# A change to a kernel

A Trainium2 kernel in Tile for eight cores. Each change is traced through the code before it is run; then its result is given, and at the end why.

## The inputs

From the reference program:

~~~python
kernel_name = 'mk_adaln_ffn_d2_seqx_r8_23f270'
~~~

The reference program's inputs, by name, type and shape, before any split over the cores:

~~~text
x: bfloat16 [2, 512, 128]
cond_1024: bfloat16 [2, 128]
mask_Bx1x1xS_ff0: bfloat16 [2, 1, 1, 512]
L0_cond_c_attn_w: bfloat16 [128, 384]
L0_cond_c_attn_b: bfloat16 [384]
L0_cond_c_proj_w: bfloat16 [128, 128]
L0_cond_c_proj_b: bfloat16 [128]
L0_cond_uk_w: bfloat16 [128, 128]
L0_cond_uk_b: bfloat16 [128]
L0_cond_uv_w: bfloat16 [128, 128]
L0_cond_uv_b: bfloat16 [128]
L0_ffn_expert_tokens: bfloat16 [8, 128]
L0_ffn_W1: bfloat16 [8, 128, 512]
L0_ffn_b1: bfloat16 [8, 512]
L0_ffn_W2: bfloat16 [8, 512, 512]
L0_ffn_b2: bfloat16 [8, 512]
L0_ffn_W3: bfloat16 [8, 512, 128]
L0_ffn_b3: bfloat16 [8, 128]
L1_cond_weight: bfloat16 [1, 128, 128, 1]
L1_ffn_gate_w: bfloat16 [128, 8]
L1_ffn_c_fc: bfloat16 [8, 128, 512]
L1_ffn_fc_bias: bfloat16 [8, 1, 512]
L1_ffn_c_proj: bfloat16 [8, 512, 128]
L1_ffn_proj_bias: bfloat16 [8, 1, 128]
~~~

## The kernel

This version passes the check below. Lines that stand in the diff are not repeated here, as marked.

~~~python
from contextlib import ExitStack
import concourse.bass as bass
import concourse.tile as tile
from concourse import mybir
F32 = mybir.dt.float32
BF = mybir.dt.bfloat16
ALU = mybir.AluOpType
AF = mybir.ActivationFunctionType
AX = mybir.AxisListType
NEG = -30000.0
SQ8 = 8.0 ** 0.5
CAP = 320.0
def input_shard_spec():
    return {
        "x": ("core_a", None, None),
        "cond_1024": ("core_a", None),
        "mask_Bx1x1xS_ff0": ("core_a", None, None, None),
    }
def kernel(tc, ins, outs):
    nc = tc.nc
    pid = nc.vector.partition_id()
# ... lines 22 to 67 stand in the diff
        for e in range(8):
# ... lines 69 to 311 stand in the diff
        mh = T([128, 1], F32, "mh")
        nc.gpsimd.memset(mh[:], -0.5)
        nc.gpsimd.tensor_scalar(out=ssq[:], in0=ssq[:], scalar1=1e-8, scalar2=None, op0=ALU.add)
        dn = T([128, 1], F32, "dn")
        nc.gpsimd.tensor_tensor(out=dn[:], in0=ssq[:], in1=mh[:], op=ALU.pow)
        nc.gpsimd.tensor_scalar(out=wm[:], in0=wm[:], scalar1=dn[:], scalar2=None, op0=ALU.mult)
        wmT_p = pp.tile([128, 128], F32, name="wmT_p", tag="mm", bufs=2)
        nc.tensor.transpose(wmT_p[:], wm[:], idf[:])
        wmT = T([128, 128], F32, "wmT")
# ... lines 321 to 332 stand in the diff
        nc.vector.tensor_copy(out=lg[:], in_=lg_p[:])
        tp1 = T([128, 8], F32, "tp1")
        nc.vector.max(out=tp1[:], in_=lg[:])
        M = T([128, 16], BF, "M")
        nc.vector.tensor_scalar(out=M[:, 0:8], in0=lg[:], scalar1=tp1[:, 0:1], scalar2=None, op0=ALU.is_ge)
        nc.vector.scalar_tensor_tensor(out=M[:, 8:16], in0=lg[:], scalar=tp1[:, 1:2], in1=M[:, 0:8],
                                       op0=ALU.is_ge, op1=ALU.subtract)
        G = T([128, 8, 16], BF, "G")
        with tc.collective(replica_groups=[list(range(8))], shared_outs=[G[:]], sems=1) as cc:
# ... lines 342 to 347 stand in the diff
        nc.scalar.activation(out=th[:], in_=dv[:], func=AF.Tanh, scale=0.5)
        pr = T([128, 2], F32, "pr")
        nc.vector.tensor_scalar(out=pr[:, 0:1], in0=th[:], scalar1=-0.5, scalar2=0.5, op0=ALU.mult, op1=ALU.add)
        nc.vector.tensor_scalar(out=pr[:, 1:2], in0=th[:], scalar1=0.5, scalar2=0.5, op0=ALU.mult, op1=ALU.add)
        A = T([128, 16], F32, "A")
# ... lines 353 to 361 stand in the diff
        nc.tensor.matmul(r_p[:], lhsT=ustr[:], rhs=PRE[:, :, 4:5, :].to_broadcast([128, 2, 4, 16]), start=True, stop=False)
        nc.tensor.matmul(r_p[:], lhsT=idb[:], rhs=PRE[:, :, 0:4, :], start=False, stop=False)
        nc.tensor.matmul(r_p[:, 1], lhsT=onesb[:], rhs=PRE[:, 0:1, 4, :].to_broadcast([128, 4, 16]), start=False, stop=False)
        for b in range(2):
            nc.tensor.matmul(r_p[:, :, :, 8:16].rearrange("p b j f -> p (b j) f"), lhsT=onesb[:],
                             rhs=PRE[:, b:b + 1, 4, 0:8].to_broadcast([128, 8, 8]), start=False, stop=b == 1)
        R = T([128, 8, 16], F32, "R")
        nc.vector.tensor_copy(out=R[:], in_=r_p.rearrange("p b j f -> p (b j) f"))
        Wt = T([128, 16], F32, "Wt")
        nc.vector.scalar_tensor_tensor(out=Wt[:], in0=R[:, bass.ds(pid, 1)].rearrange("p o f -> p (o f)"), scalar=CAP,
# ... lines 372 to 391 stand in the diff
            inc = cc.remote_dma_broadcast_einops(ev[:], fin[:], remote_sem=recv, repeat="R p f -> S p R f")
            cc.wait_inc(recv, inc, acquire=[ev[:]])
        nc.sync.dma_start(out=outs[0].rearrange("b (i j) d -> i b (j d)", j=4),
                          in_=ev.rearrange("p (b j) d -> p b (j d)", b=2))
~~~

## The check

Each version is built for the chip and then run in the instruction-level simulator with its race detector on. The run must end, and the outputs must be finite and agree with the reference within bounds. A version can fail by a data race, a semaphore race, a deadlock, NaN or inf, wrong values, a read of memory that it has not written, or a refusal by the build. The simulator fills memory that was never written with NaN and refuses most reads of bytes that still belong to an earlier tile. Tile gives a tile its slot at its first write; tiles of one tag take their slots in the order in which the code first writes them, while other ready work may be reordered; a deadlock over slots is found when the kernel is built. The race detector takes semaphore waits and drains, with what follows from them, as order. Queue order serves between TensorE's matmuls and transposes, except in the row-tile case below; on another engine it does not order a compute instruction's write after an earlier compute instruction's read, whatever the distance. It also counts as data races, when nothing orders them, two engines on one PSUM bank and 32-partition quadrant, reads included; two matmuls from different row tiles of one tiling mode into one bank and quadrant; and two Pool instructions in which different Q7 cores both read or both write the same 16 partitions, the cores being counted from each operand's start partition. A wait on an engine's compute instruction covers its earlier compute instructions. Most reads of SBUF or PSUM bytes last written under another tensor's name are refused, padding included.

## Change 1, to the kernel above

~~~diff
--- before.py
+++ after.py
@@ -22,46 +22,85 @@
     jj = pid % 4
     with tc.sbuf_pool(name="c", bufs=1) as cp, tc.sbuf_pool(name="w", bufs=3) as wp, \
             ExitStack() as stack:
-        pp = stack.enter_context(tc.psum_pool(name="ps", bufs=1))
+        pp = stack.enter_context(tc.psum_pool(name="ps", bufs=1, reuse_waits="tile"))
         def T(shape, dt, name):
             return cp.tile(shape, dt, name=name)
         x_sb = T([128, 4, 128], BF, "x_sb")
         nc.sync.dma_start(out=x_sb[:], in_=ins["x"][0].rearrange("(k p) d -> p k d", p=128))
         wa = T([128, 384], BF, "wa")
         nc.scalar.dma_start(out=wa[:], in_=ins["L0_cond_c_attn_w"][:, :])
-        rows = T([1, 1280], BF, "rows")
+        rows = T([1, 1408], BF, "rows")
         ba = rows[:, 0:384]
+        img = rows[:, 384:512]
+        ukb = rows[:, 512:640]
+        uvb = rows[:, 640:768]
+        pbr = rows[:, 768:896]
+        mrow = rows[:, 896:1408]
         nc.sync.dma_start(out=ba, in_=ins["L0_cond_c_attn_b"][:].unsqueeze(0))
-        img = rows[:, 384:512]
-        nc.scalar.dma_start(out=img, in_=ins["cond_1024"][:, :])
-        ukb = rows[:, 512:640]
-        nc.sync.dma_start(out=ukb, in_=ins["L0_cond_uk_b"][:].unsqueeze(0))
-        uvb = rows[:, 640:768]
-        nc.scalar.dma_start(out=uvb, in_=ins["L0_cond_uv_b"][:].unsqueeze(0))
-        pbr = rows[:, 768:896]
-        nc.sync.dma_start(out=pbr, in_=ins["L0_cond_c_proj_b"][:].unsqueeze(0))
-        kaug = T([2, 512], BF, "kaug")
-        nc.vector.memset(kaug[:], 1.0)
-        nc.scalar.dma_start(out=kaug[1:2, :], in_=ins["mask_Bx1x1xS_ff0"][0, 0])
+        nc.scalar.dma_start(out=mrow, in_=ins["mask_Bx1x1xS_ff0"][0, 0])
+        nc.sync.dma_start(out=img, in_=ins["cond_1024"][:, :])
         uk = T([128, 2, 128], BF, "uk")
-        nc.sync.dma_start(out=uk[:, 0], in_=ins["L0_cond_uk_w"][:, :])
-        nc.scalar.dma_start(out=uk[:, 1], in_=ins["L0_cond_uv_w"][:, :])
-        wpj = T([128, 128], BF, "wpj")
-        nc.sync.dma_start(out=wpj[:], in_=ins["L0_cond_c_proj_w"][:, :])
-        et = T([8, 128], BF, "et")
-        nc.scalar.dma_start(out=et[:], in_=ins["L0_ffn_expert_tokens"][:, :])
-        b3 = T([8, 128], BF, "b3")
-        nc.sync.dma_start(out=b3[:], in_=ins["L0_ffn_b3"][:, :])
+        nc.scalar.dma_start(out=uk[:, 0], in_=ins["L0_cond_uk_w"][:, :])
+        nc.sync.dma_start(out=uk[:, 1], in_=ins["L0_cond_uv_w"][:, :])
+        nc.scalar.dma_start(out=ukb, in_=ins["L0_cond_uk_b"][:].unsqueeze(0))
+        nc.sync.dma_start(out=uvb, in_=ins["L0_cond_uv_b"][:].unsqueeze(0))
+        idb = T([128, 128], BF, "idb")
+        onesb = T([128, 128], BF, "onesb")
+        zer = T([128, 128], BF, "zer")
+        nc.vector.memset(onesb[:], 1.0)
+        nc.gpsimd.affine_select(out=idb[:], in_=onesb[:], pattern=[[-1, 128]], compare_op=ALU.is_equal,
+                                fill=0.0, base=0, channel_multiplier=1)
+        wqp = T([128, 4, 32], BF, "wqp")
+        wkp = T([128, 4, 32], BF, "wkp")
+        arow = T([1, 4, 128], BF, "arow")
+        ukp = T([128, 4, 32], BF, "ukp")
+        uvp = T([128, 4, 9], BF, "uvp")
+        uvr = T([1, 4, 9], BF, "uvr")
+        nc.vector.memset(wqp[:], 0.0)
+        nc.vector.memset(wkp[:], 0.0)
+        nc.vector.memset(arow[:], 0.0)
+        ar4 = arow.rearrange("o t (a r) -> o t a r", a=4)
+        nc.vector.memset(ar4[:, 0, :, 9:10], 1.0)
+        nc.vector.memset(ar4[:, 1:3, :, 0:1], -1.0)
+        nc.vector.memset(ar4[:, 3, :, 9:10], SQ8)
+        nc.vector.memset(ukp[:], 0.0)
+        nc.vector.memset(uvp[:], 0.0)
+        nc.vector.memset(uvr[:], 1.0)
+        warm = T([1, 8], F32, "warm")
+        nc.vector.memset(warm[:], 0.0)
+        nc.scalar.activation(out=warm[:], in_=warm[:], func=AF.Exp)
+        nc.gpsimd.memset(zer[:], 0.0)
+        tri = T([128, 128], BF, "tri")
+        nc.gpsimd.affine_select(out=tri[:], in_=zer[:], pattern=[[-1, 128]], compare_op=ALU.is_ge,
+                                fill=NEG, base=0, channel_multiplier=1)
+        bm = T([128, 4], BF, "bm")
+        nc.gpsimd.memset(bm[:], 0.0)
+        for a in range(4):
+            nc.gpsimd.memset(bm[32 * a:32 * a + 32, a:a + 1], 1.0)
+        bdv = T([4, 4, 9], BF, "bdv")
+        nc.gpsimd.affine_select(out=bdv[:], in_=onesb[0:4, 0:36].rearrange("p (a d) -> p a d", a=4),
+                                pattern=[[-1, 4], [0, 9]], compare_op=ALU.is_equal, fill=0.0, base=0,
+                                channel_multiplier=1)
+        msel = T([128, 4, 4, 32], BF, "msel")
+        nc.gpsimd.memset(msel[:], 0.0)
+        Va = T([128, 4, 4, 9], BF, "Va")
+        nc.gpsimd.memset(Va[:], 1.0)
+        idf = T([128, 128], F32, "idf")
+        nc.gpsimd.tensor_copy(out=idf[:], in_=idb[:])
+        cst = T([32, 2, 8], F32, "cst")
+        nc.gpsimd.memset(cst[:], 0.0)
+        nc.gpsimd.memset(cst[:, 0, 4:8], 1.0)
+        nc.gpsimd.memset(cst[:, 1, 0:4], 1.0)
+        ustr = T([128, 128], BF, "ustr")
+        nc.gpsimd.affine_select(out=ustr[:], in_=onesb[:], pattern=[[1, 128]], compare_op=ALU.is_gt,
+                                fill=0.0, base=0, channel_multiplier=-1)
+        wpu = T([128, 2, 128], BF, "wpu")
+        for d in range(2):
+            nc.sync.dma_start(out=wpu[64 * d:64 * d + 64], in_=ins["L0_cond_c_proj_w"].rearrange("(u q) m -> q u m", u=2))
         ball = T([24, 512], BF, "ball")
-        nc.scalar.dma_start(out=ball[0:8, :], in_=ins["L0_ffn_b1"][:, :])
-        nc.sync.dma_start(out=ball[8:16, :], in_=ins["L0_ffn_b2"][:, :])
-        nc.scalar.dma_start(out=ball[16:24, :], in_=ins["L1_ffn_fc_bias"][:, 0, :])
-        w1c = T([128, 128], BF, "w1c")
-        nc.sync.dma_start(out=w1c[:], in_=ins["L1_cond_weight"][0, :, :, 0])
-        gw = T([128, 8], BF, "gw")
-        nc.scalar.dma_start(out=gw[:], in_=ins["L1_ffn_gate_w"][:, :])
-        pb1 = T([1, 8, 128], BF, "pb1")
-        nc.sync.dma_start(out=pb1[:], in_=ins["L1_ffn_proj_bias"].rearrange("e o d -> o e d"))
+        nc.gpsimd.dma_start(out=ball[0:8, :], in_=ins["L0_ffn_b1"][:, :])
+        nc.gpsimd.dma_start(out=ball[8:16, :], in_=ins["L0_ffn_b2"][:, :])
+        nc.gpsimd.dma_start(out=ball[16:24, :], in_=ins["L1_ffn_fc_bias"][:, 0, :])
         W1 = T([128, 8, 512], BF, "W1")
         W2 = T([128, 8, 4, 512], BF, "W2")
         W3 = T([128, 8, 4, 128], BF, "W3")
@@ -69,243 +108,223 @@
             nc.sync.dma_start(out=W1[:, e], in_=ins["L0_ffn_W1"][e])
             nc.sync.dma_start(out=W2[:, e], in_=ins["L0_ffn_W2"][e].rearrange("(p k) n -> p k n", k=4))
             nc.sync.dma_start(out=W3[:, e], in_=ins["L0_ffn_W3"][e].rearrange("(p k) n -> p k n", k=4))
+        nc.gpsimd.dma_start(out=pbr, in_=ins["L0_cond_c_proj_b"][:].unsqueeze(0))
+        et = T([8, 128], BF, "et")
+        nc.gpsimd.dma_start(out=et[:], in_=ins["L0_ffn_expert_tokens"][:, :])
+        b3 = T([8, 128], BF, "b3")
+        nc.gpsimd.dma_start(out=b3[:], in_=ins["L0_ffn_b3"][:, :])
+        w1c = T([128, 128], BF, "w1c")
+        nc.gpsimd.dma_start(out=w1c[:], in_=ins["L1_cond_weight"][0, :, :, 0])
+        gw = T([128, 8], BF, "gw")
+        nc.gpsimd.dma_start(out=gw[:], in_=ins["L1_ffn_gate_w"][:, :])
+        pb1 = T([1, 8, 128], BF, "pb1")
+        nc.gpsimd.dma_start(out=pb1[:], in_=ins["L1_ffn_proj_bias"].rearrange("e o d -> o e d"))
         F1 = T([128, 8, 512], BF, "F1")
         F2 = T([128, 8, 4, 128], BF, "F2")
         for e in range(0, 8, 4):
             nc.sync.dma_start(out=F1[:, e:e + 4], in_=ins["L1_ffn_c_fc"][e:e + 4].rearrange("e p n -> p e n"))
             nc.sync.dma_start(out=F2[:, e:e + 4], in_=ins["L1_ffn_c_proj"][e:e + 4].rearrange("e (p k) n -> p e k n", k=4))
-        idb = T([128, 128], BF, "idb")
-        onesb = T([128, 128], BF, "onesb")
-        idf = T([128, 128], F32, "idf")
-        nc.gpsimd.memset(onesb[:], 1.0)
-        nc.gpsimd.affine_select(out=idb[:], in_=onesb[:], pattern=[[-1, 128]], compare_op=ALU.is_equal,
-                                fill=0.0, base=0, channel_multiplier=1)
-        zer = T([128, 516], BF, "zer")
-        nc.gpsimd.memset(zer[:], 0.0)
-        cmt = T([128, 516], BF, "cmt")
-        nc.gpsimd.affine_select(out=cmt[:], in_=zer[:], pattern=[[-1, 516]], compare_op=ALU.is_ge,
-                                fill=NEG, base=3, channel_multiplier=4)
-        stt = T([128, 132], BF, "stt")
-        i32r = T([128, 4, 32], BF, "i32r")
-        for a in range(4):
-            s = slice(32 * a, 32 * a + 32)
-            nc.gpsimd.affine_select(out=stt[s, :], in_=zer[s, 0:132], pattern=[[-1, 132]], compare_op=ALU.is_ge,
-                                    fill=NEG, base=3, channel_multiplier=4)
-            nc.gpsimd.affine_select(out=i32r[s], in_=onesb[s].rearrange("p (k r) -> p k r", k=4),
-                                    pattern=[[0, 4], [-1, 32]], compare_op=ALU.is_equal,
-                                    fill=0.0, base=0, channel_multiplier=1)
-        PT = T([128, 16, 4, 128], BF, "PT")
-        for kb in range(1, 4):
-            nc.gpsimd.memset(PT[:, :, kb, 0:32 * kb], 0.0)
-        msel = T([128, 4, 4, 32], BF, "msel")
-        nc.gpsimd.memset(msel[:], 0.0)
-        nc.gpsimd.tensor_copy(out=idf[:], in_=idb[:])
-        ustr = T([128, 128], BF, "ustr")
-        nc.gpsimd.affine_select(out=ustr[:], in_=onesb[:], pattern=[[1, 128]], compare_op=ALU.is_gt,
-                                fill=0.0, base=0, channel_multiplier=-1)
-        wqp = T([128, 4, 4, 32], BF, "wqp")
-        wkp = T([128, 4, 4, 32], BF, "wkp")
-        aq = T([2, 4, 4, 32], BF, "aq")
-        ak = T([2, 4, 4, 32], BF, "ak")
-        nc.vector.memset(wkp[:], 0.0)
-        nc.vector.memset(wqp[:], 0.0)
-        nc.vector.memset(aq[:], 0.0)
-        nc.vector.memset(ak[:], 0.0)
-        nc.vector.tensor_copy(out=wkp[:, :, :, 1:9], in_=wa[:, 128:256].rearrange("p (t a d) -> p t a d", t=4, a=4))
-        nc.vector.tensor_copy(out=wqp[:, :, :, 1:9], in_=wa[:, 0:128].rearrange("p (t a d) -> p t a d", t=4, a=4))
-        nc.vector.memset(ak[0:2, :, :, 9:10], SQ8)
-        nc.vector.memset(ak[0:1, :, :, 9:10], 0.0)
-        nc.vector.memset(ak[0:1, :, :, 0:1], -1.0)
-        nc.vector.memset(aq[0:1, :, :, 9:10], 1.0)
-        nc.vector.tensor_copy(out=ak[0:1, :, :, 1:9], in_=ba[:, 128:256].rearrange("p (t a d) -> p t a d", t=4, a=4))
-        nc.vector.tensor_copy(out=aq[0:1, :, :, 1:9], in_=ba[:, 0:128].rearrange("p (t a d) -> p t a d", t=4, a=4))
-        cm = T([128, 512], BF, "cm")
-        nc.vector.tensor_copy(out=cm[:], in_=cmt[:, bass.ds(3 - jj, 512)])
-        st = T([128, 128], BF, "st")
-        nc.vector.tensor_copy(out=st[:], in_=stt[:, bass.ds(3 - jj, 128)])
-        xT = T([128, 128, 4], BF, "xT")
-        xTp = pp.tile([128, 512], BF, name="xTp", tag="mm")
-        for k in range(4):
-            nc.tensor.transpose(xTp[:, 128 * k:128 * k + 128], x_sb[:, k], idb[:])
-        nc.vector.tensor_copy(out=xT.rearrange("p i j -> p (i j)"), in_=xTp[:])
-        xTf = xT.rearrange("p i j -> p (i j)")
-        xTo = T([128, 128], BF, "xTo")
-        nc.vector.tensor_copy(out=xTo[:], in_=xT[:, :, bass.ds(jj, 1)].rearrange("p i j -> p (i j)"))
-        ib_p = pp.tile([128, 3, 128], F32, name="ib_p", tag="mm")
-        nc.tensor.matmul(ib_p[:, 0], lhsT=img, rhs=onesb[0:1, :], start=True, stop=True)
-        nc.tensor.matmul(ib_p[:, 1], lhsT=onesb[0:1, :], rhs=img, start=True, stop=True)
-        imgb = T([128, 2, 128], BF, "imgb")
-        nc.scalar.copy(out=imgb[:], in_=ib_p[:, 0:2])
-        ukT_p = pp.tile([128, 2, 128], BF, name="ukT_p", tag="mm")
-        nc.tensor.transpose(ukT_p[:, 0], uk[:, 0], idb[:])
-        nc.tensor.transpose(ukT_p[:, 1], uk[:, 1], idb[:])
-        ukT = T([128, 2, 128], BF, "ukT")
-        nc.scalar.copy(out=ukT[:], in_=ukT_p[:])
-        kv_p = pp.tile([128, 2, 128], F32, name="kv_p", tag="mm")
-        for q, bb in ((0, ukb), (1, uvb)):
-            nc.tensor.matmul(kv_p[:, q], lhsT=imgb[:, 0], rhs=ukT[:, q], start=True, stop=False)
-            nc.tensor.matmul(kv_p[:, q], lhsT=onesb[0:1, :], rhs=bb, start=False, stop=True)
-        kvi = T([128, 2, 128], F32, "kvi")
-        nc.scalar.copy(out=kvi[:], in_=kv_p[:])
-        qn_p = pp.tile([128, 128], F32, name="qn_p", tag="mm")
-        nc.tensor.matmul(qn_p[:], lhsT=xTo[:], rhs=wa[:, 0:128], start=True, stop=False)
-        nc.tensor.matmul(qn_p[:], lhsT=onesb[0:1, :], rhs=ba[:, 0:128], start=False, stop=True)
-        qk = T([128, 128], F32, "qk")
-        nc.vector.tensor_mul(out=qk[:], in0=qn_p[:], in1=kvi[:, 0])
-        simg = T([128, 16], F32, "simg")
-        nc.vector.tensor_reduce(out=simg[:], in_=qk.rearrange("p (h d) -> p h d", d=8), axis=AX.X, op=ALU.add)
-        KT = T([128, 4, 512], BF, "KT")
-        Q1 = T([128, 4, 128], BF, "Q1")
-        Q2 = T([128, 4, 128], BF, "Q2")
-        m32 = T([128, 16], F32, "m32")
-        Va = T([128, 4, 16, 9], BF, "Va")
-        nc.gpsimd.memset(Va[:], 1.0)
-        o_p = pp.tile([128, 16, 9], F32, name="o_p", tag="av")
-        junk = T([128, 512], BF, "junk")
-        q_p = pp.tile([128, 4, 128], F32, name="q_p", tag="mm")
-        for t in range(4):
-            nc.tensor.matmul(q_p[:, t], lhsT=wqp[:, t], rhs=xTo[:], start=True, stop=False)
-            nc.tensor.matmul(q_p[:, t], lhsT=aq[0:1, t], rhs=onesb[0:1, :], start=False, stop=True)
-        nc.scalar.copy(out=Q1[:], in_=q_p[:])
-        def kproj(t):
-            k_p = pp.tile([128, 512], F32, name="k_p", tag="s1", bufs=2)
-            nc.tensor.matmul(k_p[:], lhsT=wkp[:, t], rhs=xTf, start=True, stop=False)
-            nc.tensor.matmul(k_p[:], lhsT=ak[:, t], rhs=kaug[:], start=False, stop=True)
-            nc.scalar.copy(out=KT[:, t], in_=k_p[:])
+        def S1():
+            return pp.tile([128, 512], F32, name="s1", tag="s1", bufs=3)
+        def S2():
+            return pp.tile([128, 512], F32, name="s2", tag="s2", bufs=3)
+        def MM():
+            return pp.tile([128, 512], F32, name="mm", tag="mm", bufs=2)
+        xT = T([128, 512], BF, "xT")
+        for hf in range(2):
+            xTp = pp.tile([128, 256], BF, name="xTp", tag="s1", bufs=3)
+            for k in range(2):
+                nc.tensor.transpose(xTp[:, 128 * k:128 * k + 128], x_sb[:, 2 * hf + k], idb[:])
+            if hf == 0:
+                nc.vector.tensor_copy(out=xT[:, 0:256], in_=xTp[:])
+            else:
+                nc.scalar.copy(out=xT[:, 256:512], in_=xTp[:])
+        def heads(ap):
+            return ap.rearrange("p (u h) d -> p u h d", u=2)
+        def mine(ap):
+            v = ap.rearrange("p (u g h d) -> p u g h d", u=2, g=4, h=2)[:, :, bass.ds(jj, 1)]
+            return v.rearrange("p u o h d -> p (u o) h d")
+        nc.vector.tensor_copy(out=heads(wqp[:, :, 1:9]), in_=mine(wa[:, 0:128]))
+        nc.vector.tensor_copy(out=heads(wkp[:, :, 1:9]), in_=mine(wa[:, 128:256]))
+        nc.vector.tensor_copy(out=heads(ar4[:, 0, :, 1:9]), in_=mine(ba[:, 0:128]))
+        nc.vector.tensor_copy(out=heads(ar4[:, 1, :, 1:9]), in_=mine(ba[:, 128:256]))
+        wv = T([128, 4, 8], BF, "wv")
+        nc.vector.tensor_copy(out=heads(wv[:]), in_=mine(wa[:, 256:384]))
+        bv = T([1, 4, 8], BF, "bv")
+        nc.vector.tensor_copy(out=heads(bv[:]), in_=mine(ba[:, 256:384]))
+        bc_p = MM()
+        nc.tensor.matmul(bc_p[:, 0:1], lhsT=arow[:, 0], rhs=onesb[0:1, 0:1], start=True, stop=True)
+        nc.tensor.matmul(bc_p[:, 1:2], lhsT=arow[:, 1], rhs=onesb[0:1, 0:1], start=True, stop=True)
+        bcol = T([128, 2], F32, "bcol")
+        nc.vector.tensor_copy(out=bcol[:], in_=bc_p[:, 0:2])
+        q_p = S1()
+        nc.tensor.matmul(q_p[:], lhsT=wqp.rearrange("p a r -> p (a r)"), rhs=xT[:], start=True, stop=True)
+        k_p = S1()
+        nc.tensor.matmul(k_p[:], lhsT=wkp.rearrange("p a r -> p (a r)"), rhs=xT[:], start=True, stop=False)
+        nc.tensor.matmul(k_p[:], lhsT=arow[:, 3], rhs=mrow, start=False, stop=True)
+        Q1 = T([128, 512], BF, "Q1")
+        KT = T([128, 512], BF, "KT")
+        nc.scalar.activation(out=Q1[:], in_=q_p[:], func=AF.Identity, bias=bcol[:, 0:1])
+        nc.vector.tensor_scalar(out=KT[:], in0=k_p[:], scalar1=bcol[:, 1:2], scalar2=None, op0=ALU.add)
+        m1 = T([128, 4, 4], F32, "m1")
+        PT = T([128, 4, 4, 4, 128], BF, "PT")
+        PI = T([4, 4, 128], BF, "PI")
+        O = T([128, 4, 4, 8], F32, "O")
+        OS = T([32, 2, 4, 128], F32, "OS")
+        rec = T([128, 4, 4], F32, "rec")
+        sel = T([32, 2], F32, "sel")
+        nc.vector.tensor_copy(out=sel[:].unsqueeze(2), in_=cst[:, :, bass.ds(7 - pid, 1)])
+        def units(qb):
+            n = {3: 1, 2: 1, 1: 2, 0: 4}[qb]
+            return [list(range(a, a + n)) for a in range(0, 4, n)]
+        def pass1(qb):
+            w = 128 * (qb + 1)
+            qs = slice(128 * qb, 128 * qb + 128)
+            for hs in units(qb):
+                s_p = S1()
+                for i in range(len(hs)):
+                    nc.tensor.matmul(s_p[:, w * i + w - 128:w * i + w], lhsT=idb[:], rhs=tri[:], start=i == 0, stop=False)
+                for i, a in enumerate(hs):
+                    r = slice(32 * a, 32 * a + 32)
+                    if qb:
+                        nc.tensor.matmul(s_p[:, w * i:w * i + w - 128], lhsT=Q1[r, qs], rhs=KT[r, 0:w - 128],
+                                         start=False, stop=False)
+                    nc.tensor.matmul(s_p[:, w * i + w - 128:w * i + w], lhsT=Q1[r, qs], rhs=KT[r, qs],
+                                     start=False, stop=i == len(hs) - 1)
+                nc.vector.tensor_reduce(out=m1[:, qb, hs[0]:hs[-1] + 1],
+                                        in_=s_p[:, 0:w * len(hs)].rearrange("p (h k) -> p h k", k=w),
+                                        axis=AX.X, op=ALU.max)
+        mms = {}
+        def pass2a(qb):
+            qs = slice(128 * qb, 128 * qb + 128)
+            mm = mms[qb] = MM()
+            nc.tensor.matmul(mm[:, 300:304], lhsT=Q1[:, qs], rhs=kim[:], start=True, stop=True)
+            nc.vector.tensor_tensor(out=msel[:, qb, :, 0:1], in0=m1[:, qb].unsqueeze(2), in1=mm[:, 300:304].unsqueeze(2),
+                                    op=ALU.max)
+            nc.tensor.matmul(mm[:, 0:128], lhsT=wqp.rearrange("p a r -> p (a r)"), rhs=xT[:, qs], start=True, stop=False)
+            nc.tensor.matmul(mm[:, 0:128], lhsT=msel[:, qb].rearrange("p a r -> p (a r)"), rhs=idb[:], start=False, stop=True)
+            q2 = wp.tile([128, 128], BF, name="q2")
+            nc.scalar.activation(out=q2[:], in_=mm[:, 0:128], func=AF.Identity, bias=bcol[:, 0:1])
+            w = 128 * (qb + 1)
+            for hs in units(qb):
+                s_p = S2()
+                for i in range(len(hs)):
+                    nc.tensor.matmul(s_p[:, w * i + w - 128:w * i + w], lhsT=tri[:], rhs=idb[:], start=i == 0, stop=False)
+                for i, a in enumerate(hs):
+                    r = slice(32 * a, 32 * a + 32)
+                    for kb in range(qb + 1):
+                        nc.tensor.matmul(s_p[:, w * i + 128 * kb:w * i + 128 * kb + 128],
+                                         lhsT=KT[r, 128 * kb:128 * kb + 128], rhs=q2[r, :],
+                                         start=False, stop=kb == qb and i == len(hs) - 1)
+                nc.scalar.activation(out=PT[:, qb, hs[0]:hs[-1] + 1, 0:qb + 1],
+                                     in_=s_p[:, 0:w * len(hs)].rearrange("p (h k q) -> p h k q", h=len(hs), q=128),
+                                     func=AF.Exp, scale=1.0 / SQ8)
+            nc.tensor.matmul(mm[0:4, 128:256], lhsT=kim[:], rhs=q2[:], start=True, stop=True)
+            nc.scalar.activation(out=PI[:, qb], in_=mm[0:4, 128:256], func=AF.Exp, scale=1.0 / SQ8)
+        def pass2b(qb):
+            mm = mms[qb]
+            o_p = mm[:, 256:292]
+            nc.tensor.matmul(o_p, lhsT=PI[:, qb], rhs=vim.rearrange("p a d -> p (a d)"), start=True, stop=False)
+            for a in range(4):
+                for kb in range(qb + 1):
+                    nc.tensor.matmul(mm[:, 256 + 9 * a:265 + 9 * a], lhsT=PT[:, qb, a, kb], rhs=Va[:, kb, a],
+                                     start=False, stop=kb == qb)
+        def norm(qb):
+            mm = mms[qb]
+            o3 = mm[:, 256:292].rearrange("p (a d) -> p a d", a=4)
+            nc.vector.reciprocal(out=rec[:, qb].unsqueeze(2), in_=o3[:, :, 8:9])
+            nc.vector.tensor_mul(out=O[:, qb], in0=o3[:, :, 0:8], in1=rec[:, qb].unsqueeze(2).to_broadcast([128, 4, 8]))
+            nc.tensor.transpose(mm[0:32, 384:512], O[:, qb].rearrange("p a d -> p (a d)"), idf[:])
+            src = mm[0:32, 384:512].rearrange("p (i j) -> p j i", j=4)
+            nc.vector.tensor_scalar(out=OS[:, 0, :, 32 * qb:32 * qb + 32], in0=src, scalar1=sel[:, 0:1], scalar2=None, op0=ALU.mult)
+            nc.scalar.activation(out=OS[:, 1, :, 32 * qb:32 * qb + 32], in_=src, func=AF.Identity, scale=sel[:, 1:2])
+        kim = T([128, 4], BF, "kim")
+        vim = T([4, 4, 9], BF, "vim")
+        def image():
+            mm = MM()
+            nc.tensor.matmul(mm[:, 0:4], lhsT=img, rhs=onesb[0:1, 0:4], start=True, stop=True)
+            ic = T([128, 4], BF, "ic")
+            nc.scalar.copy(out=ic[:], in_=mm[:, 0:4])
+            uT_p = pp.tile([128, 2, 128], BF, name="uT_p", tag="s2", bufs=3)
+            for t in range(2):
+                nc.tensor.transpose(uT_p[:, t], uk[:, t], idb[:])
+            nc.vector.tensor_copy(out=heads(ukp[:, :, 1:9]), in_=mine(uT_p[:, 0]))
+            nc.vector.tensor_copy(out=heads(uvp[:, :, 0:8]), in_=mine(uT_p[:, 1]))
+            nc.vector.tensor_copy(out=heads(ar4[:, 2, :, 1:9]), in_=mine(ukb))
+            nc.vector.tensor_copy(out=heads(uvr[:, :, 0:8]), in_=mine(uvb))
+            nc.tensor.matmul(mm[:, 4:8], lhsT=ukp.rearrange("p a r -> p (a r)"), rhs=ic[:], start=True, stop=False)
+            nc.tensor.matmul(mm[:, 4:8], lhsT=arow[:, 2], rhs=onesb[0:1, 0:4], start=False, stop=True)
+            nc.tensor.matmul(mm[0:4, 8:44], lhsT=ic[:], rhs=uvp.rearrange("p a d -> p (a d)"), start=True, stop=False)
+            nc.tensor.matmul(mm[0:4, 8:44], lhsT=onesb[0:1, 0:4], rhs=uvr.rearrange("p a d -> p (a d)"), start=False, stop=True)
+            nc.vector.tensor_mul(out=kim[:], in0=mm[:, 4:8], in1=bm[:])
+            nc.vector.tensor_mul(out=vim[:], in0=mm[0:4, 8:44].rearrange("p (a d) -> p a d", a=4), in1=bdv[:])
         def vproj():
-            v_p = pp.tile([128, 4, 128], F32, name="v_p", tag="mm")
+            v_p = S2()
             for k in range(4):
-                nc.tensor.matmul(v_p[:, k], lhsT=xTf[:, 128 * k:128 * k + 128], rhs=wa[:, 256:384], start=True, stop=False)
-                nc.tensor.matmul(v_p[:, k], lhsT=onesb[0:1, :], rhs=ba[:, 256:384], start=False, stop=True)
-            nc.scalar.copy(out=Va[:, :, :, 0:8], in_=v_p.rearrange("p k (h d) -> p k h d", d=8))
-        def pass1(t):
-            for a in range(4):
-                h = 4 * t + a
-                s = slice(32 * a, 32 * a + 32)
-                s_p = pp.tile([128, 512], F32, name="s_p", tag="s1", bufs=2)
-                nc.tensor.matmul(s_p[:], lhsT=Q1[s, t], rhs=KT[s, t], start=True, stop=True)
-                nc.vector.tensor_tensor_reduce(out=junk[:], in0=s_p[:], in1=cm[:], scale=1.0,
-                                               scalar=simg[:, h:h + 1], op0=ALU.add, op1=ALU.max,
-                                               accum_out=m32[:, h:h + 1])
-            nc.vector.tensor_copy(out=msel[:, t, :, 0:1], in_=m32[:, 4 * t:4 * t + 4].unsqueeze(2))
-        def pass2(t):
-            q2_p = pp.tile([128, 128], F32, name="q2_p", tag="mm")
-            nc.tensor.matmul(q2_p[:], lhsT=wqp[:, t], rhs=xTo[:], start=True, stop=False)
-            nc.tensor.matmul(q2_p[:], lhsT=aq[0:1, t], rhs=onesb[0:1, :], start=False, stop=False)
-            nc.tensor.matmul(q2_p[:], lhsT=msel[:, t], rhs=idb[:], start=False, stop=True)
-            nc.scalar.copy(out=Q2[:, t], in_=q2_p[:])
-            s2 = pp.tile([128, 4, 4, 128], F32, name="s2", tag="s2")
-            for a in range(4):
-                s = slice(32 * a, 32 * a + 32)
-                dv = s2[:, a].rearrange("p k q -> p (k q)")
-                for kb in range(4):
-                    nc.tensor.matmul(s2[:, a, kb, 32 * kb:128], lhsT=KT[s, t, 128 * kb:128 * kb + 128],
-                                     rhs=Q2[s, t, 32 * kb:128], start=True, stop=False)
-                    nc.tensor.matmul(s2[:, a, kb, 32 * kb:32 * kb + 32], lhsT=st[s], rhs=i32r[s, 0],
-                                     start=False, stop=True)
-            for kb in range(4):
-                nc.scalar.activation(out=PT[:, 4 * t:4 * t + 4, kb, 32 * kb:128], in_=s2[:, :, kb, 32 * kb:128],
-                                     func=AF.Exp, scale=1.0 / SQ8)
-            for a in range(4):
-                h = 4 * t + a
-                for kb in range(4):
-                    nc.tensor.matmul(o_p[:, h], lhsT=PT[:, h, kb], rhs=Va[:, kb, h], start=kb == 0, stop=kb == 3)
-        kproj(0)
-        kproj(1)
+                vv = v_p[:, 32 * k:32 * k + 32]
+                nc.tensor.matmul(vv, lhsT=xT[:, 128 * k:128 * k + 128], rhs=wv.rearrange("p a d -> p (a d)"), start=True, stop=False)
+                nc.tensor.matmul(vv, lhsT=onesb[0:1, :], rhs=bv.rearrange("p a d -> p (a d)"), start=False, stop=True)
+            nc.scalar.copy(out=Va[:, :, :, 0:8], in_=v_p[:, 0:128].rearrange("p (k a d) -> p k a d", k=4, d=8))
+        pass1(3)
+        image()
+        vproj()
+        pass2a(3)
+        pass1(2)
+        pass2a(2)
+        pass2b(3)
+        pass1(1)
+        norm(3)
+        pass2a(1)
+        pass2b(2)
         pass1(0)
-        kproj(2)
-        vproj()
-        pass1(1)
-        pass2(0)
-        kproj(3)
-        pass1(2)
-        pass2(1)
-        pass1(3)
-        pass2(2)
-        pass2(3)
-        dif = T([128, 16], F32, "dif")
-        nc.vector.tensor_sub(out=dif[:], in0=simg[:], in1=msel[:, :, :, 0:1].rearrange("p t a o -> p (t a o)"))
-        pim = T([128, 16], F32, "pim")
-        nc.scalar.activation(out=pim[:], in_=dif[:], func=AF.Exp, scale=1.0 / SQ8)
-        timg = T([128, 16, 8], F32, "timg")
-        nc.vector.tensor_mul(out=timg[:], in0=kvi[:, 1].rearrange("p (h d) -> p h d", d=8),
-                             in1=pim[:].unsqueeze(2).to_broadcast([128, 16, 8]))
-        den = T([128, 16], F32, "den")
-        nc.vector.tensor_add(out=den[:], in0=o_p[:, :, 8], in1=pim[:])
-        nc.vector.reciprocal(out=den[:], in_=den[:])
-        num = T([128, 16, 8], F32, "num")
-        nc.vector.tensor_add(out=num[:], in0=o_p[:, :, 0:8], in1=timg[:])
-        nc.vector.tensor_mul(out=num[:], in0=num[:], in1=den[:].unsqueeze(2).to_broadcast([128, 16, 8]))
+        norm(2)
+        pass2a(0)
+        pass2b(1)
+        norm(1)
+        pass2b(0)
+        norm(0)
         stack.close()
         pp = stack.enter_context(tc.psum_pool(name="pf", bufs=1, reuse_waits="tile"))
-        wpf = T([128, 128], F32, "wpf")
-        nc.gpsimd.tensor_copy(out=wpf[:], in_=wpj[:])
+        OX = T([128, 2, 128], F32, "OX")
+        with tc.collective(replica_groups=[list(range(8))], shared_outs=[OX[:]], sems=1) as cc:
+            (recv,) = cc.sems
+            inc = cc.remote_dma_broadcast_einops(OX[:], OS.rearrange("p b j i -> p (b j) i"), remote_sem=recv,
+                                                 rearrange="R (u p) S i -> S (R p) u i", sizes={"u": 2, "p": 16})
+            cc.wait_inc(recv, inc, acquire=[OX[:]])
+        xTo = T([128, 128], BF, "xTo")
+        nc.vector.tensor_copy(out=xTo[:], in_=xT.rearrange("p (i j) -> p i j", j=4)[:, :, bass.ds(jj, 1)].rearrange("p i j -> p (i j)"))
+        wT_p = pp.tile([128, 2, 128], BF, name="wT_p", tag="mm", bufs=2)
+        for u in range(2):
+            nc.tensor.transpose(wT_p[:, u], wpu[:, u], idb[:])
+        wT = T([128, 2, 128], F32, "wT")
+        nc.scalar.copy(out=wT[:], in_=wT_p[:])
         etT_p = pp.tile([128, 8], BF, name="etT_p", tag="mm", bufs=2)
         nc.tensor.transpose(etT_p[:], et[:], idb[0:8, 0:8])
         etT = T([128, 8], F32, "etT")
         nc.scalar.copy(out=etT[:], in_=etT_p[:])
+        pc_p = pp.tile([128, 1], F32, name="pc_p", tag="mm", bufs=2)
+        nc.tensor.matmul(pc_p[:], lhsT=pbr, rhs=onesb[0:1, 0:1], start=True, stop=True)
+        pcol = T([128, 1], F32, "pcol")
+        nc.scalar.copy(out=pcol[:], in_=pc_p[:])
+        we_p = pp.tile([128, 3, 8], F32, name="we_p", tag="mm", bufs=2)
+        for u in range(2):
+            nc.tensor.matmul(we_p[:, u], lhsT=wT[:, u], rhs=etT[:], start=True, stop=True)
+        nc.tensor.matmul(we_p[0:1, 2], lhsT=pcol[:], rhs=etT[:], start=True, stop=True)
+        WE = T([128, 2, 8], F32, "WE")
+        nc.scalar.copy(out=WE[:], in_=we_p[:, 0:2])
+        pe1 = T([1, 8], F32, "pe1")
+        nc.scalar.copy(out=pe1[:], in_=we_p[0:1, 2])
+        onef = T([1, 128], F32, "onef")
+        nc.vector.memset(onef[:], 1.0)
         bT_p = pp.tile([128, 4, 24], BF, name="bT_p", tag="mm", bufs=2)
         for c in range(4):
             nc.tensor.transpose(bT_p[:, c], ball.rearrange("r (p c) -> r c p", c=4)[:, c], idb[0:24, 0:24])
         bT = T([128, 24, 4], F32, "bT")
         nc.scalar.copy(out=bT.rearrange("p r c -> p c r"), in_=bT_p[:])
-        oT_p = pp.tile([128, 128], F32, name="oT_p", tag="mm", bufs=2)
-        nc.tensor.transpose(oT_p[:], num.rearrange("p h d -> p (h d)"), idf[:])
-        oT = T([128, 128], F32, "oT")
-        nc.vector.tensor_copy(out=oT[:], in_=oT_p[:])
-        aT_p = pp.tile([128, 128], F32, name="aT_p", tag="mm", bufs=2)
-        nc.tensor.matmul(aT_p[:], lhsT=wpf[:], rhs=oT[:], start=True, stop=False)
-        nc.tensor.matmul(aT_p[:], lhsT=pbr, rhs=onesb[0:1, :], start=False, stop=True)
-        aTb = T([128, 128], BF, "aTb")
-        nc.vector.tensor_copy(out=aTb[:], in_=aT_p[:])
-        aTf = T([128, 128], F32, "aTf")
-        nc.vector.tensor_copy(out=aTf[:], in_=aT_p[:])
-        sc_p = pp.tile([128, 8], F32, name="sc_p", tag="mm", bufs=2)
-        nc.tensor.matmul(sc_p[:], lhsT=aTf[:], rhs=etT[:], start=True, stop=True)
-        sc = T([128, 8], F32, "sc")
-        nc.vector.tensor_copy(out=sc[:], in_=sc_p[:])
-        top = T([128, 8], F32, "top")
-        nc.vector.max(out=top[:], in_=sc[:])
-        w0 = T([128, 8], F32, "w0")
-        nc.vector.tensor_scalar(out=w0[:], in0=sc[:], scalar1=top[:, 1:2], scalar2=0.5, op0=ALU.is_ge, op1=ALU.mult)
-        w0T_p = pp.tile([8, 128], F32, name="w0T_p", tag="mm", bufs=2)
-        nc.tensor.transpose(w0T_p[:], w0[:], idf[:])
-        w0T = T([8, 128], BF, "w0T")
-        nc.vector.tensor_copy(out=w0T[:], in_=w0T_p[:])
-        xb_p = pp.tile([128, 128], F32, name="xb_p", tag="mm", bufs=2)
-        nc.tensor.matmul(xb_p[:], lhsT=w0T[:], rhs=b3[:], start=True, stop=False)
-        nc.tensor.matmul(xb_p[:], lhsT=xTo[:], rhs=idb[:], start=False, stop=True)
-        acc = T([128, 128], F32, "acc")
-        nc.vector.tensor_copy(out=acc[:], in_=xb_p[:])
-        def hidden(p, brow, name):
-            tmp = wp.tile([128, 4, 128], F32, name="tmp")
-            nc.vector.tensor_add(out=tmp[:], in0=p[:], in1=bT[:, brow].unsqueeze(2).to_broadcast([128, 4, 128]))
-            h = wp.tile([128, 4, 128], BF, name=name)
-            nc.scalar.activation(out=h[:], in_=tmp[:], func=AF.Gelu)
-            return h
-        for e in range(8):
-            h1_p = pp.tile([128, 4, 128], F32, name="h1_p", tag="s1", bufs=2)
-            w1v = W1[:, e].rearrange("p (m c) -> p c m", c=4)
-            for c in range(4):
-                nc.tensor.matmul(h1_p[:, c], lhsT=w1v[:, c], rhs=aTb[:], start=True, stop=True)
-            h1 = hidden(h1_p, e, "h1")
-            h2_p = pp.tile([128, 4, 128], F32, name="h2_p", tag="h2", bufs=2)
-            w2v = W2[:, e].rearrange("p k (m c) -> p k c m", c=4)
-            for c in range(4):
-                for k in range(4):
-                    nc.tensor.matmul(h2_p[:, c], lhsT=w2v[:, k, c], rhs=h1[:, k], start=k == 0, stop=k == 3)
-            h2 = hidden(h2_p, 8 + e, "h2")
-            y_p = pp.tile([128, 128], F32, name="y_p", tag="mm", bufs=2)
-            for k in range(4):
-                nc.tensor.matmul(y_p[:], lhsT=h2[:, k], rhs=W3[:, e, k], start=k == 0, stop=k == 3)
-            nc.vector.scalar_tensor_tensor(out=acc[:], in0=y_p[:], scalar=w0[:, e:e + 1], in1=acc[:],
-                                           op0=ALU.mult, op1=ALU.add)
+        ib_p = pp.tile([128, 128], F32, name="ib_p", tag="mm", bufs=2)
+        nc.tensor.matmul(ib_p[:], lhsT=onesb[0:1, :], rhs=img, start=True, stop=True)
         wm = T([128, 128], F32, "wm")
-        nc.gpsimd.tensor_copy(out=wm[:], in_=w1c[:])
-        wy = T([128, 128], F32, "wy")
-        nc.gpsimd.tensor_copy(out=wy[:], in_=imgb[:, 1])
-        nc.gpsimd.tensor_mul(out=wm[:], in0=wm[:], in1=wy[:])
-        nc.gpsimd.tensor_scalar(out=wm[:], in0=wm[:], scalar1=128.0 ** -0.5, scalar2=None, op0=ALU.mult)
+        nc.vector.scalar_tensor_tensor(out=wm[:], in0=ib_p[:], scalar=128.0 ** -0.5, in1=w1c[:], op0=ALU.mult, op1=ALU.mult)
         ssq = T([128, 1], F32, "ssq")
         sq = T([128, 128], F32, "sq")
         nc.scalar.activation(out=sq[:], in_=wm[:], func=AF.Square, accum_out=ssq[:])
@@ -321,12 +340,90 @@
         nc.scalar.copy(out=wmT[:], in_=wmT_p[:])
         gwf = T([128, 8], F32, "gwf")
         nc.gpsimd.tensor_copy(out=gwf[:], in_=gw[:])
+        nc.scalar.activation(out=warm[:], in_=warm[:], func=AF.Gelu)
+        OXb = T([128, 2, 128], BF, "OXb")
+        nc.vector.tensor_copy(out=OXb[:], in_=OX[:])
+        aT_p = pp.tile([128, 128], F32, name="aT_p", tag="mm", bufs=2)
+        nc.tensor.matmul(aT_p[:], lhsT=pbr, rhs=onesb[0:1, :], start=True, stop=False)
+        for u in range(2):
+            nc.tensor.matmul(aT_p[:], lhsT=wpu[:, u], rhs=OXb[:, u], start=False, stop=u == 1)
+        aTb = T([128, 128], BF, "aTb")
+        nc.vector.tensor_copy(out=aTb[:], in_=aT_p[:])
+        acc = T([128, 128], F32, "acc")
+        w0 = T([128, 8], F32, "w0")
+        def gate0():
+            sc_p = pp.tile([128, 8], F32, name="sc_p", tag="mm", bufs=2)
+            for u in range(2):
+                nc.tensor.matmul(sc_p[:], lhsT=OX[:, u], rhs=WE[:, u], start=u == 0, stop=False)
+            nc.tensor.matmul(sc_p[:], lhsT=onef[:], rhs=pe1[:], start=False, stop=True)
+            sc = T([128, 8], F32, "sc")
+            nc.vector.tensor_copy(out=sc[:], in_=sc_p[:])
+            top = T([128, 8], F32, "top")
+            nc.vector.max(out=top[:], in_=sc[:])
+            nc.vector.tensor_scalar(out=w0[:], in0=sc[:], scalar1=top[:, 1:2], scalar2=0.5, op0=ALU.is_ge, op1=ALU.mult)
+            w0T_p = pp.tile([8, 128], F32, name="w0T_p", tag="mm", bufs=2)
+            nc.tensor.transpose(w0T_p[:], w0[:], idf[:])
+            w0T = T([8, 128], BF, "w0T")
+            nc.vector.tensor_copy(out=w0T[:], in_=w0T_p[:])
+            xb_p = pp.tile([128, 128], F32, name="xb_p", tag="mm", bufs=2)
+            nc.tensor.matmul(xb_p[:], lhsT=w0T[:], rhs=b3[:], start=True, stop=False)
+            nc.tensor.matmul(xb_p[:], lhsT=xTo[:], rhs=idb[:], start=False, stop=True)
+            nc.vector.tensor_copy(out=acc[:], in_=xb_p[:])
+        def hidden(p, brow, name):
+            tmp = wp.tile([128, 4, 128], F32, name="tmp")
+            nc.vector.tensor_add(out=tmp[:], in0=p[:], in1=bT[:, brow].unsqueeze(2).to_broadcast([128, 4, 128]))
+            h = wp.tile([128, 4, 128], BF, name=name)
+            nc.scalar.activation(out=h[:], in_=tmp[:], func=AF.Gelu)
+            return h
+        h1s, h2s = {}, {}
+        def up0(e):
+            h1_p = pp.tile([128, 4, 128], F32, name="h1_p", tag="s1", bufs=2)
+            w1v = W1[:, e].rearrange("p (m c) -> p c m", c=4)
+            for c in range(4):
+                nc.tensor.matmul(h1_p[:, c], lhsT=w1v[:, c], rhs=aTb[:], start=True, stop=True)
+            h1s[e] = hidden(h1_p, e, "h1")
+        def mid0(e):
+            h2_p = pp.tile([128, 4, 128], F32, name="h2_p", tag="h2", bufs=2)
+            w2v = W2[:, e].rearrange("p k (m c) -> p k c m", c=4)
+            for c in range(4):
+                for k in range(4):
+                    nc.tensor.matmul(h2_p[:, c], lhsT=w2v[:, k, c], rhs=h1s[e][:, k], start=k == 0, stop=k == 3)
+            h2s[e] = hidden(h2_p, 8 + e, "h2")
+        def down0(e):
+            y_p = pp.tile([128, 128], F32, name="y_p", tag="y", bufs=2)
+            for k in range(4):
+                nc.tensor.matmul(y_p[:], lhsT=h2s[e][:, k], rhs=W3[:, e, k], start=k == 0, stop=k == 3)
+            nc.vector.scalar_tensor_tensor(out=acc[:], in0=y_p[:], scalar=w0[:, e:e + 1], in1=acc[:],
+                                           op0=ALU.mult, op1=ALU.add)
+        up0(0)
+        up0(1)
+        for e in range(8):
+            mid0(e)
+            if e + 2 < 8:
+                up0(e + 2)
+            if e == 0:
+                gate0()
+            else:
+                down0(e - 1)
+        down0(7)
         xc_p = pp.tile([128, 128], F32, name="xc_p", tag="mm", bufs=2)
         nc.tensor.matmul(xc_p[:], lhsT=acc[:], rhs=wmT[:], start=True, stop=True)
         xcb = T([128, 128], BF, "xcb")
         nc.vector.tensor_copy(out=xcb[:], in_=xc_p[:])
         xcf = T([128, 128], F32, "xcf")
         nc.vector.tensor_copy(out=xcf[:], in_=xc_p[:])
+        gs, y1s = {}, {}
+        def up1(e):
+            g_p = pp.tile([128, 4, 128], F32, name="g_p", tag="s1", bufs=2)
+            f1v = F1[:, e].rearrange("p (m c) -> p c m", c=4)
+            for c in range(4):
+                nc.tensor.matmul(g_p[:, c], lhsT=f1v[:, c], rhs=xcb[:], start=True, stop=True)
+            gs[e] = hidden(g_p, 16 + e, "h1")
+        def down1(e):
+            y1_p = y1s[e // 4]
+            nc.tensor.matmul(y1_p[:, e % 4], lhsT=onesb[0:1, :], rhs=pb1[:, e], start=True, stop=False)
+            for k in range(4):
+                nc.tensor.matmul(y1_p[:, e % 4], lhsT=gs[e][:, k], rhs=F2[:, e, k], start=False, stop=k == 3)
         lg_p = pp.tile([128, 8], F32, name="lg_p", tag="mm", bufs=2)
         nc.tensor.matmul(lg_p[:], lhsT=xcf[:], rhs=gwf[:], start=True, stop=True)
         lg = T([128, 8], F32, "lg")
@@ -342,6 +439,10 @@
             (recv,) = cc.sems
             inc = cc.remote_dma_broadcast_einops(G[:], M[:], remote_sem=recv, repeat="R p f -> S p R f")
             cc.wait_inc(recv, inc, acquire=[G[:]])
+        up1(0)
+        up1(1)
+        y1s[0] = pp.tile([128, 4, 128], F32, name="y1_p", tag="h2", bufs=2)
+        y1s[1] = pp.tile([128, 4, 128], F32, name="y1_p", tag="h2", bufs=2)
         dv = T([128, 1], F32, "dv")
         nc.vector.tensor_sub(out=dv[:], in0=tp1[:, 1:2], in1=tp1[:, 0:1])
         th = T([128, 1], F32, "th")
@@ -353,9 +454,11 @@
         for k in range(2):
             nc.vector.tensor_scalar(out=A[:, 8 * k:8 * k + 8], in0=M[:, 8 * k:8 * k + 8], scalar1=pr[:, k:k + 1],
                                     scalar2=None, op0=ALU.mult)
+        up1(2)
+        down1(0)
         G4 = G.rearrange("p (b j) f -> p b j f", b=2)
         PRE = T([128, 2, 5, 16], BF, "PRE")
-        nc.vector.memset(PRE[:, :, 0], 0.0)
+        nc.gpsimd.memset(PRE[:, :, 0], 0.0)
         for j in range(4):
             nc.vector.tensor_add(out=PRE[:, :, j + 1], in0=PRE[:, :, j], in1=G4[:, :, j])
         r_p = pp.tile([128, 2, 4, 16], F32, name="r_p", tag="mm", bufs=2)
@@ -372,20 +475,19 @@
                                        in1=A[:], op0=ALU.is_lt, op1=ALU.mult)
         Wc = T([128, 8], F32, "Wc")
         nc.vector.tensor_add(out=Wc[:], in0=Wt[:, 0:8], in1=Wt[:, 8:16])
-        y1_p = pp.tile([128, 8, 128], F32, name="y1_p", tag="s2")
-        for e in range(8):
-            g_p = pp.tile([128, 4, 128], F32, name="g_p", tag="s1", bufs=2)
-            f1v = F1[:, e].rearrange("p (m c) -> p c m", c=4)
-            for c in range(4):
-                nc.tensor.matmul(g_p[:, c], lhsT=f1v[:, c], rhs=xcb[:], start=True, stop=True)
-            g = hidden(g_p, 16 + e, "h1")
-            nc.tensor.matmul(y1_p[:, e], lhsT=onesb[0:1, :], rhs=pb1[:, e], start=True, stop=False)
-            for k in range(4):
-                nc.tensor.matmul(y1_p[:, e], lhsT=g[:, k], rhs=F2[:, e, k], start=False, stop=k == 3)
         fin = T([128, 128], BF, "fin")
-        for e in range(8):
-            nc.vector.scalar_tensor_tensor(out=fin[:] if e == 7 else acc[:], in0=y1_p[:, e], scalar=Wc[:, e:e + 1],
+        def comb(e):
+            nc.vector.scalar_tensor_tensor(out=fin[:] if e == 7 else acc[:], in0=y1s[e // 4][:, e % 4], scalar=Wc[:, e:e + 1],
                                            in1=acc[:], op0=ALU.mult, op1=ALU.add)
+        for e in range(3, 8):
+            up1(e)
+            down1(e - 2)
+            comb(e - 3)
+        down1(6)
+        comb(5)
+        down1(7)
+        comb(6)
+        comb(7)
         ev = T([128, 8, 128], BF, "ev")
         with tc.collective(replica_groups=[list(range(8))], shared_outs=[ev[:]], sems=1) as cc:
             (recv,) = cc.sems
~~~

### Trace

1. The diff, in order.
   - The PSUM pool `ps` gains `reuse_waits="tile"`. `rows` grows to 1408 columns and takes `mrow`. Loads move between queues.
   - New constants: `arow`, `ukp`, `uvp`, `uvr`, `tri`, `bm`, `bdv`, `cst`, `wpu`; `wqp` and `wkp` are reshaped. The old `cmt`, `stt`, `i32r` and `kaug` go.
   - Attention is rebuilt. Each core takes four heads over all 512 queries, with tags `s1` (3), `s2` (3) and `mm` (2). Blocks are `pass1`, `pass2a`, `pass2b`, `norm`, `image` and `vproj`.
   - A new collective moves `OS` to `OX`. The pool `pf` uses `mm`, `s1`, `h2` and `y`, two slots each.
   - The router is computed through `WE`, and both expert loops are pipelined (`up0`/`mid0`/`down0`, `up1`/`down1`/`comb`).

2. PSUM space. `ps` holds 3 + 3 + 2 = 8 tiles of one bank each. The widest, `[128, 512]` F32, is 2048 bytes, exactly a bank. `pf` holds 2 + 2 + 2 + 2 = 8. The eight banks suffice in both pools.

3. Can the `mm` slots lock up? First writes run: `bc_p`, the image tile, `mms[3]`, `mms[2]`, `mms[1]`, `mms[0]`. `mms[3]` takes the slot of `bc_p`, whose last reader is the `bcol` copy. `mms[2]` takes the image slot after `vim`. `mms[1]` needs `mms[3]` finished, and `norm(3)` is written before `pass2a(1)`. `mms[0]` needs `mms[2]`, and `norm(2)` precedes `pass2a(0)`. No cycle.

4. Are bytes written before they are read? `PT` is written only for `0:qb + 1`, and `pass2b` reads `for kb in range(qb + 1)`. `msel` is cleared whole before `msel[:, qb, :, 0:1]` is filled. `Va` starts at 1.0, keeping column 8. `OS` is filled by four `norm` calls, 32 columns per `j` each: 4 x 32 = 128. `OX` comes whole from the collective: 8 senders x 16 rows = 128 partitions, two `u`, 128 `i`. All are covered.

5. Accumulation flags in the shared `mm` bank. In `pass2a(3)` columns 300:304 use start and stop, and are read by the vector max. Then 0:128 opens with start, accumulates once and closes. Then 128:256 on partitions 0 to 3 starts and stops. In `pass2b`, 256:292 opens with start, and the per-head matmuls add with `start=False` onto columns whose bits that first matmul set. The next start in the bank is the transpose in `norm`, after both reads of `o3`. No group is open when another clears bits, so on the chip the sums stay right. Engine reads of this bank against TensorE writes, and the paired vector and scalar reads of `src`, lie within one tile, whose accesses from two engines Tile serialises.

6. Flags in `pass1`. For `qb = 3`, the tri matmul on columns 384:512 starts and clears the bank's bits; columns 0:384 then find clear bits and overwrite, and 384:512 add. For `qb = 1`, `start=i == 0` clears once; the second tri matmul on columns 384:512 overwrites where bits are clear. Values would be as intended.

7. Row tiles in `pass1`. The lines are `r = slice(32 * a, 32 * a + 32)` and `lhsT=Q1[r, qs], rhs=KT[r, qs]`: a contraction of 32 rows starting at partition 32a, so the row tile is 32a. The output is all 128 partitions of one bank. Does one bank ever receive two row tiles?
   - `qb = 3`: `units` gives `n = 1`, so units [0], [1], [2], [3]. Each `S1()` tile gets one head: the tri matmul over the full array, then two matmuls from one row tile.
   - `qb = 2`: again `n = 1`, w = 384. One row tile per bank.
   - `qb = 1`: `n = 2`, units [0, 1] and [2, 3], w = 256. One `s_p` gets head 0 on columns 0:128 and 128:256 from rows 0:32, then head 1 on columns 256:384 and 384:512 from rows 32:64. Bytes 0:1024 and 1024:2048 lie in the same 2 KiB bank, on the same four quadrants.
   - `qb = 0`: `n = 4`, w = 128. Four row tiles, 0, 32, 64 and 96, write columns 0, 128, 256 and 384 of one bank, one directly after another.

8. Does anything order those pairs? The matmul on row tile 0 into 128:256 is followed at once by that on row tile 32 into 256:384, with no instruction of another engine between. No data dependency exists either: the columns are disjoint. The full-array tri matmuls come before both heads, in the first inner loop, so they do not separate them. The Trainium skill's PSUM page says two TensorE writes from different row tiles of one tiling mode into one bank and quadrant raise a collision, and that software must order them. Both instructions here are in the same mode: 32 rows, 128 output columns. Within one tile Tile leaves two TensorE instructions to queue order, which does not serve across row tiles. The pair is unordered.

9. The removed code handled this differently: each head's `s_p` was its own bank, and `s2` was `[128, 4, 4, 128]` F32, 2048 bytes per head, one bank each. The change packs heads into one bank, losing that separation.

10. The same holds in `pass2a(1)` and `pass2a(0)`: `lhsT=KT[r, ...]`, `rhs=q2[r, :]` with two and then four row tiles into one `S2()` bank. Bytes stay disjoint; the bank does not.

11. Remaining places. The new Pool operands `bm`, `bdv`, `cst`, `tri` and `PRE[:, :, 0]` are all SBUF, as they must be. `wm` takes one PSUM input, `ib_p`, and one SBUF input. `h1` has three slots; `up1(3)` needs the slot last read by `down1(0)`, written earlier. `y1s` takes the two `h2` slots after the last `mid0`. `comb(0)` runs after `down1(0)`, and its reads share a tile with later `down1` writes, so they are serialised. These close.

12. Forecast. No build refusal, slot cycle or unwritten read emerges. The first fault to be met is in `pass1(1)`: head 0's last matmul and head 1's first, different row tiles into one bank and quadrant with nothing between. It arises on every schedule, since TensorE keeps both adjacent in the same mode. A data race is expected.

Verdict before the run: it fails with a data race (chance of passing: 5 in 100).

### Result

The version failed with a data race.

~~~text
concourse.bass_interp.WorkerRaceCondition: Worker process crashed during simulation: 1 (exit code 1), 2 (exit code 1), 3 (exit code 1), 4 (exit code 1), 5 (exit code 1), 6 (exit code 1), 7 (exit code 1), 8 (exit code 1)
Worker 1 raised bass_rust.PsumBankConflict: PSUM bank conflict (core 0): PE WRITE(s1_412) and the earlier PE WRITE(s1_412) both use PSUM bank 0, partitions 0-31, and nothing orders them: the earlier instruction is PE instruction #144 and engine PE is only synchronized with PE instructions through #108. PSUM collision: two Tensor Engine matmuls from different row tiles (stationary operands at SBUF partitions 0 and 32, tiling mode 32x128) write the same PSUM bank quadrant (partitions 0-127 and 0-127) without ordering. The PE array runs different row tiles of one tiling mode concurrently; on trn2 [cut]
Prior Instruction I-416 :  PE Matmult out=[dt.float32@s1_412_set+128:[[512, 128], [1, 128]]] in=[dt.bfloat16@KT_245_set+128:[[512, 32], [1, 128]], dt.bfloat16@Q1_244_set+128:[[512, 32], [1, 128]]] start_tensor_calc=False stop_tensor_calc=False tile_size=(32, 128) tile_position=(0, 0) ldweights=False  layer=timed_kernel
Current Instruction I-417 :  PE Matmult out=[dt.float32@s1_412_set+256:[[512, 128], [1, 128]]] in=[dt.bfloat16@KT_245_set+16384:[[512, 32], [1, 128]], dt.bfloat16@Q1_244_set+16512:[[512, 32], [1, 128]]] start_tensor_calc=False stop_tensor_calc=False tile_size=(32, 128) tile_position=(32, 0) ldweights=False  layer=timed_kernel
Prior Instruction Traceback:
File "kernel.py", line 275, in kernel
pass1(1)
File "kernel.py", line 192, in pass1
nc.tensor.matmul(s_p[:, w * i + w - 128:w * i + w], lhsT=Q1[r, qs], rhs=KT[r, qs],
~~~

## Why change 1 failed

Another version passed the same check. Against the failing version:

~~~diff
--- before.py
+++ after.py
@@ -175,7 +175,7 @@
         sel = T([32, 2], F32, "sel")
         nc.vector.tensor_copy(out=sel[:].unsqueeze(2), in_=cst[:, :, bass.ds(7 - pid, 1)])
         def units(qb):
-            n = {3: 1, 2: 1, 1: 2, 0: 4}[qb]
+            n = 1
             return [list(range(a, a + n)) for a in range(0, 4, n)]
         def pass1(qb):
             w = 128 * (qb + 1)
@@ -228,7 +228,7 @@
             for a in range(4):
                 for kb in range(qb + 1):
                     nc.tensor.matmul(mm[:, 256 + 9 * a:265 + 9 * a], lhsT=PT[:, qb, a, kb], rhs=Va[:, kb, a],
-                                     start=False, stop=kb == qb)
+                                     start=False, stop=kb == qb and a == 3)
         def norm(qb):
             mm = mms[qb]
             o3 = mm[:, 256:292].rearrange("p (a d) -> p a d", a=4)
~~~

In `pass1(1)`, `units` takes `n = 2` from `{3: 1, 2: 1, 1: 2, 0: 4}`, so one `s_p` bank serves two heads. With `r = slice(32 * a, 32 * a + 32)`, head 0's diagonal matmul (I-416, tile position (0, 0), output from element 128) is followed at once by head 1's first matmul (I-417, tile position (32, 0), output from element 256). Both write all 128 partitions of bank 0 in tiling mode 32x128, and PE is synchronised with itself only through #108, before #144. Columns are disjoint, but the bank is shared.

The rule is in the message and on the Trainium skill's PSUM page: different row tiles of one mode must not write one bank and quadrant unordered.

`n = 1` in the first hunk removes it. Each `s_p` tile from `S1()` or `S2()` then holds one head, hence one row tile, and two live tiles have separate banks. The same line covers `pass1(0)` and the score matmuls of `pass2a(1)` and `pass2a(0)`, which the failing run did not report. This cures the fault. The `stop` edit in the second hunk has no part in it.

The hazard is real on a chip: the page measured error 1004 at four or more fp32 columns per matmul, and these write 128.

The trace in hindsight. The forecast was right, and by the reported cause. Steps 7 and 8 decided it: two row tiles on columns 128:256 and 256:384 of one bank, with nothing between; the message names exactly that pair. Step 7's bytes recount correctly: head 1 covers 1024:2048 of the same 2 KiB bank.

Step 12's "on every schedule", with its reason that TensorE keeps both adjacent, is more than the code proves: Tile may place other ready work between the two matmuls. The run shows one schedule, in which nothing orders them.

Step 10's second site, `pass2a(1)` and `pass2a(0)`, is not reported by the failing run; the passing version lacks it through `n = 1`.

The pass of the other version settles, for the check only, the doubts closed in steps 2 to 4 and 11, step 5 but for the `stop` flags of `pass2b`, which it changes, and step 6 for one head per bank. Step 6's flags for `qb = 1` with two heads in a bank are not settled by it, since `n = 1` removes that case.

To carry over. When a change packs several narrow-contraction matmuls into one PSUM tile, list each operand's start partition: heads at partitions 0, 32, 64 and 96 are different row tiles, and disjoint columns of one bank do not separate them.
